# A change to a kernel

A Trainium2 kernel in raw Bass. Each change is traced through the code before it is run; then its result is given, and at the end why.

## The inputs

From the reference program:

~~~python
kernel_name = 'mk_vit_tower_d2_tok_img1024_r4_8de3d7'
~~~

The reference program's inputs, by name, type and shape:

~~~text
x: float32 [128, 3, 128, 128]
L0_tok_pixel_masks: float32 [4, 1, 168, 168]
L0_tok_conv_w: float32 [256, 3, 14, 14]
L0_tok_class_emb: float32 [256]
L0_tok_la_ln_q_g: float32 [256]
L0_tok_la_ln_q_b: float32 [256]
L0_tok_la_wq: float32 [256, 256]
L0_tok_la_ln_kv_g: float32 [256]
L0_tok_la_ln_kv_b: float32 [256]
L0_tok_la_wkv: float32 [256, 512]
L0_tok_la_proj_w: float32 [256, 256]
L0_tok_la_proj_b: float32 [256]
L0_tok_ga_ln_q_g: float32 [256]
L0_tok_ga_ln_q_b: float32 [256]
L0_tok_ga_wq: float32 [256, 256]
L0_tok_ga_ln_kv_g: float32 [256]
L0_tok_ga_ln_kv_b: float32 [256]
L0_tok_ga_wkv: float32 [256, 512]
L0_tok_ga_proj_w: float32 [256, 256]
L0_tok_ga_proj_b: float32 [256]
L0_tok_mod_w: float32 [256, 256]
L0_tok_mod_b: float32 [256]
L0_attn_Wq: float32 [256, 256]
L0_attn_bq: float32 [256]
L0_attn_Wk: float32 [256, 256]
L0_attn_bk: float32 [256]
L0_attn_Wv: float32 [256, 256]
L0_attn_bv: float32 [256]
L0_attn_Wo: float32 [256, 256]
L0_ffn_router_w: float32 [256, 8]
L0_ffn_w1: float32 [8, 256, 1024]
L0_ffn_b1: float32 [8, 1024]
L0_ffn_w2: float32 [8, 1024, 256]
L0_ffn_b2: float32 [8, 256]
L0_ffn_gamma: float32 [8, 256]
L0_ffn_beta: float32 [8, 256]
L1_attn_Wqkv: float32 [768, 256]
L1_attn_Wout: float32 [256, 256]
L1_ffn_base_W: float32 [256, 256]
L1_ffn_base_b: float32 [256]
L1_ffn_shared_A: float32 [16, 256]
L1_ffn_shared_B: float32 [256, 16]
L1_ffn_routed_A: float32 [6, 16, 256]
L1_ffn_routed_B: float32 [6, 256, 16]
L1_ffn_router_W: float32 [6, 256]
L1_ffn_router_b: float32 [6]
~~~

## The kernel

This version passes the check below. Parts that the changes do not touch are left out, as marked.

~~~python
from contextlib import ExitStack
import concourse.bass as bass
from concourse import mybir
ALU = mybir.AluOpType
ACT = mybir.ActivationFunctionType
AX = mybir.AxisListType.X
F32 = mybir.dt.float32
F32R = mybir.dt.float32r
U32 = mybir.dt.uint32
P = 128
C = 256
CH = C // P
NW = 9
NP = 9
KC = 5
KREST = 588 - 4 * P
GRP = 3
H8, DH8 = 8, 32
H16, D16 = 16, 16
T = NW + 1
QKV = 3 * C
E, FF = 8, 1024
FC = FF // P
BT = 2
NB = T // BT
BW = BT * P
PIECES = 8
E6, R16 = 6, 16
LOW = (E6 + 1) * R16
ZW = LOW + E6
NEG4 = -4.0e9
VECS = ["la_ln_q_g", "la_ln_q_b", "la_ln_kv_g", "la_ln_kv_b", "ga_ln_q_g", "ga_ln_q_b", "ga_ln_kv_g", "ga_ln_kv_b"]
LAQ, LAKV, GAQ, GAKV = 0, 4, 8, 12
ROWS = ["la_proj_b", "mod_b", "ga_proj_b", "class_emb"]
def earlier(k, cycle, slots=2):
    return slots if k >= slots else k + cycle - (k + ((cycle - 1 - k) // slots) * slots)
def vision_tower(nc, d, out):
    ctx = ExitStack()
    with ctx:
        def sb(name, shape, dt=F32, scope=None):
            return (scope or ctx).enter_context(nc.sbuf_tensor(name, shape, dt))
        sems = {}
        def sem(name):
            if name not in sems:
                sems[name] = ctx.enter_context(nc.semaphore(name))
            return sems[name]
        pair = [ctx.enter_context(nc.psum_tensor(f"banks{2 * i}", [P, 2, 512], F32)) for i in range(4)]
        def bank(i, a=0, b=C):
            return pair[i // 2][:, i % 2, a:b]
# ... lines 50 to 60 left out
        def h_at(t, n=1):
            return h[:, t * C:(t + n) * C]
# ... lines 63 to 70 left out
        x_hi = sb("x_hi", [P, NP, KC * P], F32R, tok)
# ... lines 72 to 112 left out
        a_bias = sb("a_bias", [64, QKV], F32, att)
# ... lines 114 to 192 left out
        def phase(eng, n):
            eng.drain().then_inc(sem("phase_ended"), 1)
            eng.wait_ge(sem("phase_ended"), 5 * n)
        def mm3(pe, dst, a, b, start, stop):
            pe.matmul(dst, a[0], b[0], start=start, stop=False)
            pe.matmul(dst, a[0], b[1], start=False, stop=False)
            return pe.matmul(dst, a[1], b[0], start=False, stop=stop)
        def mm_rows(pe, dst, aT, w, a, b):
            for c in range(CH):
                last = pe.matmul(dst, aT[:, c * P:(c + 1) * P], w[:, c, a:b], start=(c == 0), stop=(c == CH - 1))
            return last
        def turn(pe, dst, src):
            for c in range(CH):
                last = pe.transpose(dst[:, c * P:(c + 1) * P], src[:, c * P:(c + 1) * P], ident[:, :])
            return last
        class Chain:
            def __init__(self, eng, name):
                self.eng, self.sem, self.n = eng, sem(name), 0
            def __call__(self, ins):
                ins.then_inc(self.sem, 1)
                self.n += 1
                self.eng.wait_ge(self.sem, self.n)
        SET = {"class": 1, "attention 0": 2, "experts": 1, "attention 1": 0, "low rank": 1}
        BEFORE = {"class": 0, "attention 0": 0, "experts": 1, "attention 1": NW, "low rank": 2}
        BATCHES = [("class", 0, NW - 1), ("attention 0", 0, NW - 2), ("class", NW - 1, NW), ("attention 0", NW - 2, NW - 1),
# ... lines 218 to 220 left out
        def batch_of(which, part):
            n = [i for i, b in enumerate(BATCHES) if b[0] == which][part]
            return (NW + n,) + BATCHES[n][1:] + (SET[which],)
        def inverse_std(pool, n, a=0, b=T, i=0):
            pool.wait_ge(sem("var_made"), n + 1)
            pool.tensor_tensor(rstd[i][:, a:b], veps[i][:, a:b], mhalf[:, a:b], ALU.pow).then_inc(sem("rstd_made"), 1)
        def shift_of(dve, n, a=0, b=T, i=0):
            dve.wait_ge(sem("rstd_made"), n + 1)
            dve.scalar_tensor_tensor(out=nmr[i][:, a:b], in0=mv[i][:, a:b, 0], scalar=-1.0, in1=rstd[i][:, a:b],
                                     op0=ALU.mult, op1=ALU.mult).then_inc(sem("nmr_made"), 1)
        def tile_stats(dve, which, t, src):
            i = SET[which]
            dve.bn_stats(stats[i][:, t, :], src).then_inc(sem(f"stats_made{i}"), 1)
            dve.wait_ge(sem(f"stats_made{i}"), T * BEFORE[which] + t + 1)
            dve.tensor_copy(spare[:, 0:1], spare[:, 1:2]).then_inc(sem("spacer"), 1)
            dve.bn_aggr(mv[i][:, t, :], stats[i][:, t, :]).then_inc(sem(f"aggr_made{i}"), 1)
        def add_eps(dve, which, part):
            n, a, b, i = batch_of(which, part)
            dve.wait_ge(sem(f"aggr_made{i}"), T * BEFORE[which] + b)
            dve.tensor_scalar(veps[i][:, a:b], mv[i][:, a:b, 1], 1e-5, None, ALU.add).then_inc(sem("var_made"), 1)
        def end_stats(dve, which, part=0):
            add_eps(dve, which, part)
            shift_of(dve, *batch_of(which, part))
        def normalized_scales(act, which, part=0):
            act.wait_ge(sem("nmr_made"), batch_of(which, part)[0] + 1)
        def normalize(act, dst, src, t, i=0):
            return act.activation(dst, src, ACT.Identity, scale=rstd[i][:, t:t + 1], bias=nmr[i][:, t:t + 1])
        def affine(act, dst, src, v, name):
            for c in range(CH):
                act.activation(dst[:, c * P:(c + 1) * P], src[:, c * P:(c + 1) * P], ACT.Identity,
                               scale=vecs[:, v + c:v + c + 1], bias=vecs[:, v + 2 + c:v + 3 + c]).then_inc(sem(name), 1)
        def load_x(sp, n, g, first=False):
            if not first:
                sp.wait_ge(sem("x_lo_made"), NP * (n - 1) + GRP * g + GRP)
            a, b = GRP * g, GRP * g + GRP
# ... lines 256 to 259 left out
        def split_x_hi(act, n, k):
            act.wait_ge(sem(f"x_loaded{k // GRP}"), 32 * (n + 1))
            if n > 0:
                act.wait_ge(sem("conv_done"), NP * (n - 1) + k + 1)
            act.activation(x_hi[:, k, :], xraw[:, k].rearrange("p c b -> p (c b)"), ACT.Copy)\
               .then_inc(sem("x_hi_made"), 1)
        def split_x_lo(pool, n, k):
            pool.wait_ge(sem("x_hi_made"), NP * n + k + 1)
            pool.tensor_tensor(x_lo[:, k, :], xraw[:, k].rearrange("p c b -> p (c b)"), x_hi[:, k, :],
                               ALU.subtract).then_inc(sem("x_lo_made"), 1)
        def conv(pe, n, k):
            if n > 0 or k >= 2:
                pe.wait_ge(sem("pe_copied"), NP * n + k + 1 - earlier(k, NP))
            if k < 2 and n >= 4:
                pe.wait_ge(sem("localT_made" if k == 0 else "patch_made"), n - 3)
            pe.wait_ge(sem("x_lo_made"), NP * n + k + 1)
            for c in range(KC):
                a = [x[:, k, c * P:(c + 1) * P] for x in (x_hi, x_lo)]
                last = mm3(pe, bank(k % 2), a, (wc_hi[:, c, :], wc_lo[:, c, :]), c == 0, c == KC - 1)
            last.then_inc(sem("conv_done"), 1)
        def copy_pe(act, n, k):
            if n > 0:
                act.wait_ge(sem("xn_made"), NP * (n - 1) + k + 1)
                act.wait_ge(sem("summed"), (NP - 1) * n)
            act.wait_ge(sem("conv_done"), NP * n + k + 1)
            act.activation(pe_sb[:, k * C:(k + 1) * C], bank(k % 2), ACT.Copy).then_inc(sem("pe_copied"), 1)
        def measure(dve, n, k):
# ... lines 287 to 309 left out
        def normalize_patch(act, n, k):
            act.wait_ge(sem("nmr_made"), n + 1)
            if n > 0:
                act.wait_ge(sem("xT_done"), NP * (n - 1) + k + 1)
            normalize(act, xn[:, k * C:(k + 1) * C], pe_sb[:, k * C:(k + 1) * C], k).then_inc(sem("xn_made"), 1)
        def turn_patch(pe, n, k):
            pe.wait_ge(sem("xn_made"), NP * n + k + 1)
            if n > 0 or k >= 2:
                pe.wait_ge(sem("xg_lo_made"), NP * n + k + 1 - earlier(k, NP))
            turn(pe, bank(2 + k % 2), xn[:, k * C:(k + 1) * C]).then_inc(sem("xT_done"), 1)
        def split_xT_hi(act, n, k):
            if n > 0 or k >= 2:
                act.wait_ge(sem("kv_done"), NP * n + k + 1 - earlier(k, NP))
            act.wait_ge(sem("xT_done"), NP * n + k + 1)
            act.activation(xg_hi[:, k % 2, :], bank(2 + k % 2), ACT.Copy).then_inc(sem("xg_hi_made"), 1)
        def split_xT_lo(dve, n, k):
            dve.wait_ge(sem("xg_hi_made"), NP * n + k + 1)
            dve.tensor_tensor(xg_lo[:, k % 2, :], bank(2 + k % 2), xg_hi[:, k % 2, :], ALU.subtract)\
               .then_inc(sem("xg_lo_made"), 1)
# ... lines 329 to 333 left out
            for c in range(CH):
                a = [x[:, k % 2, c * P:(c + 1) * P] for x in (xg_hi, xg_lo)]
                last = mm3(pe, dst, a, (wkv_hi[:, c, :], wkv_lo[:, c, :]), c == 0, c == CH - 1)
            last.then_inc(sem("kv_done"), 1)
        def copy_kv(act, n, k):
            if 0 < n < NW - 1:
                act.wait_ge(sem("vprod_made"), n)
            act.wait_ge(sem("kv_done"), NP * n + k + 1)
            act.activation(kv_of(n)[:, k, :], bank(4 + k % 2, 0, 512), ACT.Copy).then_inc(sem("kv_copied"), 1)
        def normalize_red(act, n):
            act.wait_ge(sem("nmr_made"), n + 1)
            if n > 0:
                act.wait_ge(sem("redT_done"), n)
            normalize(act, redn[:, :], red[:, :], NP).then_inc(sem("redn_made"), 1)
        def turn_red(pe, n):
            pe.wait_ge(sem("redn_made"), n + 1)
            turn(pe, bank(6), redn).then_inc(sem("redT_done"), 1)
        def affine_red(act, n):
            if n > 0:
                act.wait_ge(sem("q_done"), n)
            act.wait_ge(sem("redT_done"), n + 1)
            affine(act, redT, bank(6), LAQ, "redT_made")
        def project_q(pe, n):
            pe.wait_ge(sem("redT_made"), CH * (n + 1))
            mm_rows(pe, bank(7), redT, w_q, 0, C).then_inc(sem("q_done"), 1)
        def copy_q(act, n):
            act.wait_ge(sem("q_done"), n + 1)
            if n > 0:
                act.wait_ge(sem("score_made"), n)
            act.activation(q_sb[:, :], bank(7), ACT.Copy, scale=C ** -0.5).then_inc(sem("q_made"), 1)
        def by_head(x):
            return x[:, 0:NP * H8].rearrange("p (k h) -> p h k", k=NP)
        def by_key(x, slots=NP):
            return x[:, 0:slots * H8].rearrange("p (k h) -> p k h", k=slots)
        def over_keys(x):
            return x.unsqueeze(1).broadcast_to([P, NP, H8])
        def kv_of(n):
            return a_qkv[:, :, 0:2 * C] if n == NW - 1 else kv_sb if n < NW else g_kv
        def slots_of(n):
            return NP + 1 if n < NW else NP
        def score(dve, n, parts=(0, 1, 2)):
            ns = slots_of(n)
            q, kv = (q_sb if n < NW else g_q), kv_of(n)
            if 0 in parts:
                dve.wait_ge(sem("kv_copied"), NP * (n + 1))
                dve.wait_ge(sem("q_made"), n + 1)
                if n == NW - 1:
                    dve.wait_ge(sem("kvb_made"), 2)
                dve.tensor_tensor(prod[:, 0:ns * C].rearrange("p (k c) -> p k c", k=ns), kv[:, 0:ns, 0:C],
                                  q[:, :].unsqueeze(1).broadcast_to([P, ns, C]), ALU.mult).then_inc(sem("score_link"), 1)
            if 1 in parts:
                dve.wait_ge(sem("score_link"), 4 * n + 1)
                dve.tensor_reduce(sc[:, 0:ns * H8], prod[:, 0:ns * C].rearrange("p (x d) -> p x d", d=DH8), AX, ALU.add)\
                   .then_inc(sem("score_link"), 1)
            if 2 in parts:
                dve.wait_ge(sem("score_link"), 4 * n + 2)
                links = 2
                if n < NW:
                    dve.tensor_tensor(by_key(sc), by_key(sc), over_keys(sc[:, NP * H8:]), ALU.add)\
                       .then_inc(sem("score_link"), 1)
                    dve.wait_ge(sem("score_link"), 4 * n + 3)
                    links = 3
                dve.tensor_reduce(smax[:, :], by_head(sc), AX, ALU.max).then_inc(sem("score_link"), 1)
                dve.wait_ge(sem("score_link"), 4 * n + links + 1)
                dve.tensor_tensor(by_key(sc), by_key(sc), over_keys(smax[:, :]), ALU.subtract).then_inc(sem("score_made"), 1)
        def weigh(dve, n):
            dve.wait_ge(sem("exp_made"), n + 1)
            dve.tensor_reduce(den[:, :], by_head(pr), AX, ALU.add).then_inc(sem("weigh_link"), 1)
            dve.wait_ge(sem("weigh_link"), 2 * n + 1)
            dve.reciprocal(rden[:, :], den[:, :]).then_inc(sem("weigh_link"), 1)
            dve.wait_ge(sem("weigh_link"), 2 * n + 2)
            dve.tensor_tensor(by_key(attn), by_key(pr), over_keys(rden[:, :]), ALU.mult).then_inc(sem("attn_made"), 1)
        def value_prod(pool, n):
            ns = slots_of(n)
            pool.wait_ge(sem("attn_made"), n + 1)
            kv = kv_of(n)
            pool.tensor_tensor(vprod[:, 0:ns * C].rearrange("p (k h d) -> p k h d", k=ns, d=DH8),
                               kv[:, 0:ns, C:2 * C].rearrange("p k (h d) -> p k h d", d=DH8),
                               by_key(attn, ns).unsqueeze(3).broadcast_to([P, ns, H8, DH8]), ALU.mult)\
                .then_inc(sem("vprod_made"), 1)
        def aggregate(dve, n, half):
            ns = slots_of(n)
            at = slice(half * P, (half + 1) * P)
            if half == 0:
                dve.wait_ge(sem("vprod_made"), n + 1)
                if n > 0:
                    dve.wait_ge(sem("aggT_done"), n)
            dve.tensor_reduce(agg[:, at], vprod[:, 0:ns * C].rearrange("p (k c) -> p c k", k=ns)[:, at], AX, ALU.add)\
               .then_inc(sem("agg_made"), 1)
        def exponent(act, n):
            act.wait_ge(sem("score_made"), n + 1)
            act.activation(pr[:, :], sc[:, 0:NP * H8], ACT.Exp).then_inc(sem("exp_made"), 1)
        def turn_agg(pe, n):
            pe.wait_ge(sem("agg_made"), 2 * (n + 1))
            if n < NW - 1:
                pe.wait_ge(sem("redT_made"), CH * (n + 2))
            else:
                pe.wait_ge(sem("aggT_copied"), n)
            turn(pe, bank(6), agg).then_inc(sem("aggT_done"), 1)
        def copy_aggT(act, n):
            act.wait_ge(sem("aggT_done"), n + 1)
            if n > 0:
                act.wait_ge(sem("proj_done"), n)
            act.activation(aggT[:, :], bank(6), ACT.Copy).then_inc(sem("aggT_copied"), 1)
        def project_agg(pe, n):
            pe.wait_ge(sem("aggT_copied"), n + 1)
            if n < NW - 1:
                pe.wait_ge(sem("q_made"), n + 2)
            else:
                pe.wait_ge(sem("local_made"), n)
            mm_rows(pe, bank(7), aggT, w_proj, 0, C).then_inc(sem("proj_done"), 1)
        def add_local(dve, n):
            dve.wait_ge(sem("residual_made"), n + 1)
            dve.wait_ge(sem("proj_done"), n + 1)
            dve.tensor_tensor(local[:, bass.ds(n * C, C)], bank(7), local[:, bass.ds(n * C, C)], ALU.add)\
               .then_inc(sem("local_made"), 1)
        def turn_local(pe, n, b=0):
            pe.wait_ge(sem("local_made"), n + 1)
            if b == 0:
                pe.wait_ge(sem("pe_copied"), NP * min(n + 4, NW))
            else:
                pe.wait_ge(sem("aggT_copied"), n + 1)
            turn(pe, bank(b), local[:, n * C:(n + 1) * C]).then_inc(sem("local_turned"), 1)
        def copy_localT(dve, n, b=0):
            dve.wait_ge(sem("local_turned"), n + 1)
            if n >= 2:
                dve.wait_ge(sem("mod_done"), n - 1)
            dve.tensor_copy(localT[:, n % 2, :], bank(b)).then_inc(sem("localT_made"), 1)
        def project_mod(pe, n, b=1):
            pe.wait_ge(sem("localT_made"), n + 1)
            mm_rows(pe, bank(b), localT[:, n % 2, :], w_mod, 0, C).then_inc(sem("mod_done"), 1)
        def token_out(dve, n, b=1):
            dve.wait_ge(sem("mod_done"), n + 1)
            dve.tensor_tensor(h_at(n), bank(b), rows[:, C:2 * C], ALU.add).then_inc(sem("patch_made"), 1)
            dve.wait_ge(sem("patch_made"), n + 1)
            tile_stats(dve, "attention 0", n, h_at(n))
        def round_pe(pe, n, first, last):
            if not last:
                for k in range(NP - 1):
                    conv(pe, n + 1, k)
            turn_patch(pe, n, 0)
            turn_red(pe, n)
            if not last:
                conv(pe, n + 1, NP - 1)
            for k in range(NP):
                if k + 1 < NP:
                    turn_patch(pe, n, k + 1)
                project_kv(pe, n, k)
                if k == 2:
                    project_q(pe, n)
                if not first and k == (7 if last else 4):
                    turn_agg(pe, n - 1)
                if not first and k == (8 if last else 6):
                    project_agg(pe, n - 1)
                if n >= 2 and k == 2:
                    turn_local(pe, n - 2)
                if n >= 2 and k == 6:
                    project_mod(pe, n - 2)
        EARLY = 6
        def round_act(act, n, first, last, second_last):
            normalize_red(act, n)
            for k in range(2 if last else NP):
                normalize_patch(act, n, k)
                if not last:
                    if k < NP - EARLY:
                        split_x_hi(act, n + 1, EARLY + k)
                    if k:
                        copy_pe(act, n + 1, k - 1)
                if not (first or last) and k == 5:
                    exponent(act, n - 1)
            split_xT_hi(act, n, 0)
            if not last:
                copy_pe(act, n + 1, NP - 1)
            affine_red(act, n)
            for k in range(NP):
                if last and k + 2 < NP:
                    normalize_patch(act, n, k + 2)
                if k + 1 < NP:
                    split_xT_hi(act, n, k + 1)
                if k == 3:
                    copy_q(act, n)
                if last and k == 3:
                    exponent(act, n - 1)
                if not first and k == (NP - 1 if last else 5):
                    copy_aggT(act, n - 1)
                copy_kv(act, n, k)
                if not (last or second_last) and k < EARLY:
                    split_x_hi(act, n + 2, k)
        def round_pool(pool, n, first, last, second_last):
            if not last:
                for k in range(EARLY, NP):
                    split_x_lo(pool, n + 1, k)
            if last:
                inverse_std(pool, *batch_of("class", 0))
            if not first:
                value_prod(pool, n - 1)
            if not (last or second_last):
                for k in range(3):
                    split_x_lo(pool, n + 2, k)
            if not last:
                pool.wait_ge(sem("xn_made"), NP * (n + 1))
                pool.wait_ge(sem("redn_made"), n + 1)
                inverse_std(pool, n + 1)
            if not (last or second_last):
                for k in range(3, EARLY):
                    split_x_lo(pool, n + 2, k)
        def last_round_dve(dve):
            n = NW - 1
            add_eps(dve, "class", 0)
            dve.wait_ge(sem("conv_done"), NP * NW)
            dve.tensor_copy(kv_of(n)[:, NP, :], kv_sb[:, NP, :]).then_inc(sem("kvb_made"), 1)
            split_xT_lo(dve, n, 0)
            shift_of(dve, *batch_of("class", 0))
            split_xT_lo(dve, n, 1)
            score(dve, n - 1, (0,))
            split_xT_lo(dve, n, 2)
            score(dve, n - 1, (1,))
            split_xT_lo(dve, n, 3)
            score(dve, n - 1, (2,))
            split_xT_lo(dve, n, 4)
            weigh(dve, n - 1)
            split_xT_lo(dve, n, 5)
            copy_localT(dve, n - 2)
            split_xT_lo(dve, n, 6)
            split_xT_lo(dve, n, 7)
            aggregate(dve, n - 1, 0)
            aggregate(dve, n - 1, 1)
            split_xT_lo(dve, n, 8)
            token_out(dve, n - 2)
            add_eps(dve, "attention 0", 0)
        def round_dve(dve, n, first):
            if not first:
                score(dve, n - 1)
            for k in range(NP - 1):
                measure(dve, n + 1, k)
                if not first and k == 3:
                    weigh(dve, n - 1)
            split_xT_lo(dve, n, 0)
            measure(dve, n + 1, NP - 1)
            for k in range(1, NP):
                split_xT_lo(dve, n, k)
                if not first and k in (2, 3):
                    aggregate(dve, n - 1, k - 2)
                if k == 4:
                    reduce_window(dve, n + 1)
                if n >= 2 and k == 5:
                    copy_localT(dve, n - 2)
                if k == 7:
                    shift_of(dve, n + 1)
                if not first and k == 7:
                    add_local(dve, n - 1)
                if not first and k == 8:
                    local_stats(dve, n - 1)
            if n >= 2:
                token_out(dve, n - 2)
        def local_stats(dve, n):
            dve.wait_ge(sem("local_made"), n + 1)
            tile_stats(dve, "class", n + 1, local[:, n * C:(n + 1) * C])
        def turn_g(pe, s):
            pe.wait_ge(sem("ga_xn_made"), s + 1)
            if s >= 2:
                pe.wait_ge(sem("gnT_made"), CH * (s - 1))
            if s == NW:
                pe.wait_ge(sem("localT_made"), NW)
            dst = bank(6) if s == NW else bank(2 + s % 2)
            turn(pe, dst, redn[:, :] if s == 0 else xn[:, (s - 1) * C:s * C]).then_inc(sem("ga_turned"), 1)
        def project_g(pe, s):
            pe.wait_ge(sem("gnT_made"), CH * (s + 1))
            if s == 0:
                pe.wait_ge(sem("kv_copied"), NP * NW)
                mm_rows(pe, bank(4), gnT[:, 0, :], w_gq, 0, C).then_inc(sem("q_done"), 1)
                return
            if s == 2:
                pe.wait_ge(sem("q_made"), NW + 1)
            elif s == NW:
                pe.wait_ge(sem("patch_made"), NW)
            elif s >= 3:
                pe.wait_ge(sem("kv_copied"), NP * NW + s - 2)
            dst = bank(7, 0, 2 * C) if s == NW else bank(4 + s % 2, 0, 2 * C)
            mm_rows(pe, dst, gnT[:, s % 2, :], w_gkv, 0, 2 * C).then_inc(sem("kv_done"), 1)
        def pe_end(pe):
            turn_g(pe, 0)
            for s in range(NW):
                if s + 1 < NW:
                    turn_g(pe, s + 1)
                project_g(pe, s)
                if s == 2:
                    turn_local(pe, NW - 2)
                if s == 4:
                    project_mod(pe, NW - 2)
            pe.wait_ge(sem("patch_made"), NW - 1)
            pe.wait_ge(sem("kv_copied"), NP * NW + NW - 1)
            pe_start_attention(pe, 0)
            def meanwhile(half_tile):
                if half_tile == 0:
                    turn_agg(pe, NW - 1)
                if half_tile == 1:
                    project_agg(pe, NW - 1)
                if half_tile == 2:
# ... lines 633 to 653 left out
        def norm_g(act, s):
            normalize(act, xn[:, (s - 1) * C:s * C], local[:, (s - 1) * C:s * C], s, 1).then_inc(sem("ga_xn_made"), 1)
# ... lines 656 to 662 left out
        def copy_gkv(act, s):
            act.wait_ge(sem("kv_done"), NP * NW + s)
            act.activation(g_kv[:, s - 1, :], bank(7, 0, 2 * C) if s == NW else bank(4 + s % 2, 0, 2 * C), ACT.Copy)\
               .then_inc(sem("kv_copied"), 1)
# ... lines 667 to 772 left out
        ENDS = {"qkv_made": 2 * T, "s_made": 2, "exp_made": 2, "p_made": 2}
        HALF = T // 2
        VALUES_ON_POOL = (0, 2, 4, 6, 8)
        SUMS_ON_DVE = (1, 3, 5, 9)
        def seen(layer, name, count):
            return count + layer * ENDS.get(name, T)
        def keys(layer, t):
            return T if layer == 0 else t + 1
        def score_jobs(layer, t):
            jobs = [("row", t + 1, t in (2, 5) if layer == 0 else t % 2 == 1)]
            if layer == 0 and t:
                jobs.append(("column", t, True))
            return jobs
        SUMS_ON_PE = {(T - 3, "column"): 6, (T - 2, "column"): 0}
        def summed_on_pe(layer, t, kind):
            return layer == 0 and (t, kind) in SUMS_ON_PE
        def pool_jobs(layer):
            return [(t, kind, n) for t in range(T) for kind, n, pooled in score_jobs(layer, t) if pooled]
        def used_count(layer, i):
            done = pool_jobs(0) * layer + pool_jobs(layer)[:i + 1]
            return len(done) - sum(summed_on_pe(0, t, kind) for t, kind, _ in (pool_jobs(0) if layer else done))
        def of_query(x, t, n):
            return x[:, t * T * H16:(t * T + n) * H16]
        def score_products(eng, kind, t, n, slot):
            first, second = (C, 0) if kind == "row" else (0, C)
            return eng.tensor_tensor(slot[:, 0:n * C].rearrange("p (s c) -> p s c", s=n), a_qkv[:, 0:n, first:first + C],
                                     a_qkv[:, t, second:second + C].unsqueeze(1).broadcast_to([P, n, C]), ALU.mult)
        def score_place(kind, t, n):
            s4 = a_s[:, :].rearrange("p (t s h) -> p t s h", t=T, s=T)
            return s4[:, t, 0:n, :] if kind == "row" else s4[:, 0:n, t, :]
# ... lines 803 to 808 left out
        def half_scores(x, layer, g):
            nk = HALF if layer == 1 and g == 0 else T
            return x[:, :].rearrange("p (t s h) -> p t s h", t=T, s=T)[:, g * HALF:(g + 1) * HALF, 0:nk, :]
        VALUES_ON_DVE = [t for t in range(T) if t not in VALUES_ON_POOL]
        def value_slot(t):
            if t in VALUES_ON_POOL:
                return a_prod[:, 2 + VALUES_ON_POOL.index(t) % 2, :]
            return a_prod[:, VALUES_ON_DVE.index(t) % 2, :]
        def wait_value_slot(eng, layer, t):
            mine = VALUES_ON_POOL if t in VALUES_ON_POOL else VALUES_ON_DVE
            i = mine.index(t)
            if i >= 2:
                eng.wait_ge(sem("a_o_turned"), seen(layer, "o_turned", mine[i - 2] + 1))
        def pool_scores(pool, layer, first, last):
            jobs = pool_jobs(layer)
            for i, (t, kind, n) in enumerate(jobs):
                if first <= t < last:
                    pool.wait_ge(sem("a_qkv_made"), seen(layer, "qkv_made", 2 * t + 1))
                    if i >= 2 and summed_on_pe(layer, *jobs[i - 2][:2]):
# ... lines 828 to 853 left out
        def copy_sums(act):
            for i, (t, kind) in enumerate(SUMS_ON_PE):
                act.wait_ge(sem("a_summed"), i + 1)
                act.activation(score_place(kind, t, t), bank(SUMS_ON_PE[t, kind], 0, t * H16)
                               .rearrange("p (s h) -> p s h", s=t), ACT.Copy).then_inc(sem("a_sums_copied"), 1)
        def pe_start_attention(pe, layer):
            if layer == 0:
                pe.wait_ge(sem("a_w_loaded"), 80)
# ... lines 862 to 864 left out
        def turn_x(pe, layer, t):
            pe.wait_ge(sem("a_xn_made"), seen(layer, "xn_made", t + 1))
            if t >= 2:
                pe.wait_ge(sem("a_xT_made"), seen(layer, "xT_made", t - 1))
            turn(pe, bank(t % 2), a_xn[:, t % 2, :]).then_inc(sem("a_turned"), 1)
# ... lines 870 to 908 left out
            def project_o(t):
                pe.wait_ge(sem("a_oT_made"), seen(layer, "oT_made", t + 1))
                if t >= 2:
                    pe.wait_ge(sem("a_h_made"), seen(layer, "h_made", t - 1))
                mm_rows(pe, bank(6 + t % 2), a_oT[:, t % 2, :], wo, 0, C).then_inc(sem("a_o_done"), 1)
# ... lines 914 to 918 left out
        def norm_x(act, layer, t):
            if t >= 2:
                act.wait_ge(sem("a_turned"), seen(layer, "turned", t - 1))
            normalize(act, a_xn[:, t % 2, :], h_at(t), t, SET[f"attention {layer}"]).then_inc(sem("a_xn_made"), 1)
        def copy_xT(act, layer, t):
            act.wait_ge(sem("a_turned"), seen(layer, "turned", t + 1))
            if t >= 2:
                act.wait_ge(sem("a_qkv_done"), seen(layer, "qkv_done", t - 1))
            act.activation(a_xT[:, t % 2, :], bank(t % 2), ACT.Copy).then_inc(sem("a_xT_made"), 1)
        def copy_qkv(act, layer, t):
            act.wait_ge(sem("a_qkv_done"), seen(layer, "qkv_done", t + 1))
            act.activation(a_qkv[:, t, 0:2 * C], bank(2 + t % 2, 0, 2 * C), ACT.Copy).then_inc(sem("a_qkv_made"), 1)
            act.activation(a_qkv[:, t, 2 * C:3 * C], bank(4 + t % 2), ACT.Copy).then_inc(sem("a_qkv_made"), 1)
# ... lines 932 to 955 left out
            dve.wait_ge(sem("a_w_loaded"), 80)
# ... lines 957 to 960 left out
        def clip(dve, link, layer, kind, t, n):
            if layer == 1:
                st = score_place(kind, t, n)
                link(dve.tensor_scalar(st, st, -40.0, 40.0, ALU.max, ALU.min))
        def add_up(dve, kind, t, n, slot):
            return dve.tensor_reduce(score_place(kind, t, n), slot[:, 0:n * C].rearrange(
                "p (s h d) -> p s h d", s=n, d=D16), AX, ALU.add)
# ... lines 968 to 992 left out
            def half(x, g):
                return x[:, g * HALF * H16:(g + 1) * HALF * H16].rearrange("p (t h) -> p t h", t=HALF)
            def over_s(x, g, nk):
                return half(x, g).unsqueeze(2).broadcast_to([P, HALF, nk, H16])
# ... lines 997 to 1029 left out
        def add_o(dve, layer, t):
            dve.wait_ge(sem("a_o_done"), seen(layer, "o_done", t + 1))
            dve.tensor_tensor(h_at(t), bank(6 + t % 2), h_at(t), ALU.add).then_inc(sem("a_h_made"), 1)
            dve.wait_ge(sem("a_h_made"), seen(layer, "h_made", t + 1))
            tile_stats(dve, "experts" if layer == 0 else "low rank", t, h_at(t))
# ... lines 1035 to 1048 left out
        STEPS = 2 * NB * FC
        LAG = 3
        START = {"gelu_made": 2, "hid_made": 2, "down_made": FC, "res_made": 2, "gm_made": 2}
        def made(name, count):
            return count + START.get(name, 0)
        def where(j):
            par, r = divmod(j, NB * FC)
            b, fc = divmod(r, FC)
            return par, b, fc, par * NB + b
        def turn_bank(t):
            return bank((0, 1, 4, 5)[t % 4])
        def pe_experts(pe):
            pe.wait_ge(sem("moe_small_loaded"), 32)
            def turn_x2(t):
                pe.wait_ge(sem("x2_made"), t + 1)
                if t >= 4:
                    pe.wait_ge(sem("x2T_made"), t - 3)
                turn(pe, turn_bank(t), x2[:, t * C:(t + 1) * C]).then_inc(sem("x2_turned"), 1)
# ... lines 1067 to 1123 left out
        def load_expert(sp, e):
            rows_of = slice(e * P, (e + 1) * P)
            sp.dma_start(w1raw[e % 2][:, :], d["w1"][rows_of, :]).then_inc(sem(f"w_loaded{e % 2}"), 16)
            sp.dma_start(w2raw[e % 2][:, :], d["w2"][rows_of, :]).then_inc(sem(f"w_loaded{e % 2}"), 16)
# ... lines 1128 to 1133 left out
        def piece(j):
            r = j % (NB * FC)
            return r // 4 if r % 4 == 2 and r // 4 < PIECES else None
        def weight_piece(par, i):
            n = CH * FF * 2 // PIECES
            a = (i % 4) * n
            return [x[par][:, a:a + n] for x in ((w1raw, w1_hi, w1_lo) if i < 4 else (w2raw, w2_hi, w2_lo))]
# ... lines 1141 to 1156 left out
            def norm(t):
                if t == T - BT:
                    normalized_scales(act, "experts", 1)
                normalize(act, x2[:, t * C:(t + 1) * C], h_at(t), t, 1).then_inc(sem("x2_made"), 1)
# ... lines 1161 to 1170 left out
            def copy_gT(b):
                act.wait_ge(sem("g_turned"), b + 1)
                act.activation(gT[:, BT * b:BT * b + BT, :], bank(6, 0, 2 * C)[0:E, :]
                               .rearrange("e (u c) -> e u c", u=BT)[:, :, 0:P], ACT.Copy).then_inc(sem("gT_made"), 1)
# ... lines 1175 to 1202 left out
            def block_scale(ep, blk):
                pool.wait_ge(sem("bvar_made"), 2 * NB * ep + blk + 1)
                pool.tensor_tensor(brs[:, :], bve[:, :], mhalf[:, 0:BT], ALU.pow).then_inc(sem("brstd_made"), 1)
# ... lines 1206 to 1240 left out
            def copy_logits(t):
                dve.wait_ge(sem("lg_done"), t + 1)
                dve.tensor_copy(lg[:, t, :], bank(2 + t % 2, 0, E)).then_inc(sem("lg_made"), 1)
# ... lines 1244 to 1297 left out
                    dve.tensor_scalar(nr[:, blk % 2, u * C:(u + 1) * C], res[:, u * C:(u + 1) * C], bmv[:, u, 0:1],
                                      bsc[:, u:u + 1], ALU.subtract, ALU.mult).then_inc(sem("nr_made"), 1)
                dve.wait_ge(sem("nr_made"), BT * (n + 1))
            def add_beta(b):
                dve.wait_ge(sem("beta_done"), b + 1)
                dve.tensor_tensor(h_at(BT * b, BT), bank(7, 0, BT * C), h_at(BT * b, BT), ALU.add).then_inc(sem("beta_added"), 1)
            def finished(b):
                dve.wait_ge(sem("y_added"), NB * (E - 1) + b + 1)
                for t in range(BT * b, BT * b + BT):
                    tile_stats(dve, "attention 1", t, h_at(t))
            for g in range(E // 2 * STEPS):
                ep, j = divmod(g, STEPS)
                par, b, fc, blk = where(j)
                split_hidden(ep, j)
                if g >= FC and fc == 3:
                    block_stats(*divmod(g // FC - 1, 2 * NB))
                if g >= FC and fc == 5:
                    block_normalize(*divmod(g // FC - 1, 2 * NB))
                if g < NB * FC and fc == 7:
                    add_beta(b)
                if 2 * ep + par == E - 1 and b >= 2 and fc == 6:
                    finished(b - 2)
            block_stats(*divmod(E * NB - 1, 2 * NB))
            finished(NB - 2)
            add_eps(dve, "attention 1", 0)
            block_normalize(*divmod(E * NB - 1, 2 * NB))
            shift_of(dve, *batch_of("attention 1", 0))
            finished(NB - 1)
            end_stats(dve, "attention 1", 1)
        def out_bank(t, n=1):
            b = (4, 5, 6, 7, 2)[t // 2]
            return bank(b, t % 2 * C, (t % 2 + n) * C)
        def pe_lora(pe):
            pe.wait_ge(sem("z_loaded"), 64)
            def turn_z(t):
                pe.wait_ge(sem("z_xn_made"), t + 1)
                if t >= 4:
                    pe.wait_ge(sem("z_xT_made"), t - 3)
                turn(pe, turn_bank(t), z_xn[:, t % 4, :]).then_inc(sem("z_turned"), 1)
            turn_z(0)
            turn_z(1)
            for t in range(T):
                if t + 2 < T:
                    turn_z(t + 2)
                pe.wait_ge(sem("z_xT_made"), t + 1)
                if t >= 2:
                    pe.wait_ge(sem("z_made"), t - 1)
                mm_rows(pe, bank(2 + t % 2, 0, ZW), z_xT[:, t, :], z_w, 0, ZW).then_inc(sem("z_done"), 1)
            pe.wait_ge(sem("z_made"), T)
            for t in range(T):
                for c in range(CH):
                    pe.matmul(out_bank(t), z_xT[:, t, c * P:(c + 1) * P], z_base[:, c, :],
                              start=(c == 0 and t % 2 == 0), stop=False)
            for t in range(T + 1):
                if t < T:
                    pe.wait_ge(sem("z_s_made"), 2 * (t + 1))
                    if t >= 2:
                        pe.wait_ge(sem("z_sT_made"), t - 1)
                    pe.transpose(bank(t % 2, 0, P)[0:LOW, :], z_s[:, t, :], ident[:, :]).then_inc(sem("z_s_turned"), 1)
                if t:
                    pe.wait_ge(sem("z_sT_made"), t)
                    pe.matmul(out_bank(t - 1), z_sT[0:LOW, (t - 1) % 2, :], z_b[:, :], start=False, stop=(t % 2 == 0))\
                      .then_inc(sem("z_out_done"), 1)
        def act_lora(act):
            normalized_scales(act, "low rank", 0)
            def norm(t):
                if t == T - BT:
                    normalized_scales(act, "low rank", 1)
                if t >= 4:
                    act.wait_ge(sem("z_turned"), t - 3)
                normalize(act, z_xn[:, t % 4, :], h_at(t), t, 1).then_inc(sem("z_xn_made"), 1)
            for t in range(3):
                norm(t)
            for t in range(T):
                if t + 3 < T:
                    norm(t + 3)
                act.wait_ge(sem("z_turned"), t + 1)
                act.activation(z_xT[:, t, :], turn_bank(t), ACT.Copy).then_inc(sem("z_xT_made"), 1)
            act.wait_ge(sem("z_l_made"), 1)
            act.activation(z_p[:, :, :], z_l[:, :, :], ACT.Exp).then_inc(sem("z_exp_made"), 1)
            for t in range(T):
                act.wait_ge(sem("z_s_turned"), t + 1)
                if t >= 2:
                    act.wait_ge(sem("z_out_done"), t - 1)
                act.activation(z_sT[0:LOW, t % 2, :], bank(t % 2, 0, P)[0:LOW, :], ACT.Copy).then_inc(sem("z_sT_made"), 1)
        def dve_lora(dve):
            link = Chain(dve, "z_link")
            dve.wait_ge(sem("z_loaded"), 64)
            link(dve.memset(z_g[:, :, :], -1.0))
            for t in range(T):
                dve.wait_ge(sem("z_done"), t + 1)
                dve.tensor_copy(z[:, t, :], bank(2 + t % 2, 0, ZW)).then_inc(sem("z_made"), 1)
                dve.tensor_tensor(h_at(t), h_at(t), z_rows[:, 0:C], ALU.add).then_inc(sem("z_h_made"), 1)
            dve.wait_ge(sem("z_made"), T)
            over = lambda x, n: x[:, :].unsqueeze(2).broadcast_to([P, T, n])
            link(dve.tensor_tensor(z_l[:, :, :], z[:, :, LOW:ZW],
                                   z_rows[:, C:C + E6].unsqueeze(1).broadcast_to([P, T, E6]), ALU.add))
            link(dve.tensor_reduce(z_max[:, :], z_l[:, :, :], AX, ALU.max))
            dve.tensor_tensor(z_l[:, :, :], z_l[:, :, :], over(z_max, E6), ALU.subtract).then_inc(sem("z_l_made"), 1)
            dve.wait_ge(sem("z_exp_made"), 1)
            link(dve.tensor_reduce(z_sum[:, :], z_p[:, :, :], AX, ALU.add))
            link(dve.reciprocal(z_rec[:, :], z_sum[:, :]))
            link(dve.tensor_tensor(z_g[:, :, 0:E6], z_p[:, :, :], over(z_rec, E6), ALU.mult))
            top_two(dve, link, z_g, z_top, z_topi, z_topf, T)
            link(dve.tensor_reduce(z_sum[:, :], z_top[:, :, 0:2], AX, ALU.add))
            link(dve.tensor_scalar(z_sum[:, :], z_sum[:, :], 1e-6, None, ALU.add))
            link(dve.reciprocal(z_rec[:, :], z_sum[:, :]))
            link(dve.tensor_tensor(z_tw[:, :, :], z_top[:, :, 0:2], over(z_rec, 2), ALU.mult))
            spread(dve, link, z_topf, z_tw, z_hot, z_sw, E6)
            for t in range(T):
                dve.tensor_copy(z_s[:, t, 0:R16], z[:, t, 0:R16]).then_inc(sem("z_s_made"), 1)
                dve.tensor_tensor(z_s[:, t, R16:LOW].rearrange("p (e r) -> p e r", e=E6),
                                  z[:, t, R16:LOW].rearrange("p (e r) -> p e r", e=E6),
                                  z_sw[:, t, :].unsqueeze(2).broadcast_to([P, E6, R16]), ALU.mult)\
                   .then_inc(sem("z_s_made"), 1)
            dve.wait_ge(sem("z_h_made"), T)
            for t in range(0, T, 2):
                dve.wait_ge(sem("z_out_done"), t + 2)
                dve.tensor_tensor(z_o[:, t:t + 2, :], out_bank(t, 2), h_at(t, 2), ALU.add).then_inc(sem("z_out_made"), 1)
        @block.sync
        def _(sp):
            sp.dma_start(wc_raw[:, 0:4, :], d["conv_main"].rearrange("p (c n) -> p c n", c=4)).then_inc(sem("wc_loaded"), 16)
            sp.wait_ge(sem("pads_zeroed"), 2)
            sp.dma_start(wc_raw[0:KREST, 4, :], d["conv_rest"]).then_inc(sem("wc_loaded"), 16)
            for g in range(NP // GRP):
                load_x(sp, 0, g, first=True)
            two = lambda name: d[name].rearrange("(c p) n -> p c n", p=P)
            sp.dma_start(wkv_raw[:, :, :], two("la_wkv")).then_inc(sem("wkv_loaded"), 16)
            sp.dma_start(vecs[:, :], d["vecs"]).then_inc(sem("wkv_loaded"), 16)
            sp.dma_start(rows[:, :], d["rows"].broadcast_to([P, len(ROWS) * C])).then_inc(sem("wkv_loaded"), 16)
            for dst, name in ((w_q, "la_wq"), (w_proj, "la_proj_w"), (w_mod, "mod_w"), (w_gq, "ga_wq"),
                              (w_gkv, "ga_wkv"), (w_gproj, "ga_proj_w")):
                sp.dma_start(dst[:, :, :], two(name)).then_inc(sem("tok_w_loaded"), 16)
            with sp.Fori(1, NW) as n:
                for g in range(NP // GRP):
                    load_x(sp, n, g)
            sp.wait_ge(sem("x_lo_made"), NP * NW)
            for layer in range(2):
                sp.dma_start(a_w[layer][:, :, :], two(f"qkv_w{layer}")).then_inc(sem("a_w_loaded"), 16)
                sp.dma_start(a_wo[layer][:, :, :], two(f"o_w{layer}")).then_inc(sem("a_w_loaded"), 16)
            sp.dma_start(a_bias[:, :], d["qkv_b"].broadcast_to([64, QKV])).then_inc(sem("a_w_loaded"), 16)
            phase(sp, 1)
            sp.wait_ge(sem("a_s_made"), 2)
            for e in range(2):
                load_expert(sp, e)
            sp.dma_start(w_rt[:, :, :], two("router_w")).then_inc(sem("moe_small_loaded"), 16)
            sp.dma_start(beta[:, :], d["beta"]).then_inc(sem("moe_small_loaded"), 16)
            for e in range(2):
                load_vectors(sp, e)
            phase(sp, 2)
            for e in range(2, E):
                sp.wait_ge(sem("w_lo_made"), PIECES * (e - 1))
                load_expert(sp, e)
                sp.wait_ge(sem("y_added"), NB * (e - 1))
                load_vectors(sp, e)
            phase(sp, 3)
            sp.dma_start(z_w[:, :, :], two("z_w")).then_inc(sem("z_loaded"), 16)
            sp.dma_start(z_b[:, :], d["z_b"]).then_inc(sem("z_loaded"), 16)
            sp.dma_start(z_base[:, :, :], two("base_w")).then_inc(sem("z_loaded"), 16)
            sp.dma_start(z_rows[:, :], d["z_rows"].broadcast_to([P, C + E6])).then_inc(sem("z_loaded"), 16)
            phase(sp, 4)
            for i in range(T // 2):
                sp.wait_ge(sem("z_out_made"), i + 1)
                sp.dma_start(out[:, 2 * i:2 * i + 2, :], z_o[:, 2 * i:2 * i + 2, :]).then_inc(sem("stored"), 16)
            sp.wait_ge(sem("stored"), 16 * (T // 2))
        @block.gpsimd
        def _(pool):
            pool.memset(ident[:, :], 0.0).then_inc(sem("ident_zeroed"), 1)
            pool.memset(mhalf[:, :], -0.5).then_inc(sem("consts_made"), 1)
            pool.memset(xraw[:, :, 4, :], 0.0).then_inc(sem("pads_zeroed"), 1)
            pool.wait_ge(sem("ident_zeroed"), 1)
            pool.affine_select(out=ident[:, :], in_=ident[:, :], compare_op=ALU.not_equal, fill=1.0,
                               base=0, pattern=[[-1, P]], channel_multiplier=1).then_inc(sem("consts_made"), 1)
            pool.iota(iota[:, :], pattern=[[1, 8]], base=0, channel_multiplier=0,
                      allow_small_or_imprecise_dtypes=True).then_inc(sem("consts_made"), 1)
            for k in range(NP):
                split_x_lo(pool, 0, k)
            pool.wait_ge(sem("consts_made"), 1)
            inverse_std(pool, 0)
            for k in range(EARLY):
                split_x_lo(pool, 1, k)
            round_pool(pool, 0, True, False, False)
            for n in range(1, NW - 2):
                round_pool(pool, n, False, False, False)
            round_pool(pool, NW - 2, False, False, True)
            round_pool(pool, NW - 1, False, True, False)
            pool_end(pool)
            phase(pool, 1)
            pool_attention(pool, 0)
            phase(pool, 2)
            pool_experts(pool)
            phase(pool, 3)
            pool_attention(pool, 1)
            phase(pool, 4)
        @block.tensor
        def _(pe):
            pe.wait_ge(sem("consts_made"), 3)
            pe.wait_ge(sem("wc_made"), 2)
            for k in range(NP):
                conv(pe, 0, k)
            pe.wait_ge(sem("bias_columns"), CH)
            mm_rows(pe, bank(4, 0, 2 * C), aggT, wkv_raw, 0, 2 * C).then_inc(sem("kvb_done"), 1)
            pe.wait_ge(sem("wkv_lo_made"), CH)
            pe.wait_ge(sem("kvb_made"), 1)
            pe.wait_ge(sem("tok_w_loaded"), 96)
            round_pe(pe, 0, True, False)
            for n in range(1, NW - 1):
                round_pe(pe, n, False, False)
            round_pe(pe, NW - 1, False, True)
            pe_end(pe)
            phase(pe, 1)
            pe_attention(pe, 0)
            phase(pe, 2)
            pe_experts(pe)
            phase(pe, 3)
            pe_attention(pe, 1)
            phase(pe, 4)
            pe_lora(pe)
        @block.scalar
        def _(act):
            act.wait_ge(sem("wc_loaded"), 32)
            act.activation(wc_hi[:, :, :], wc_raw[:, :, :], ACT.Copy).then_inc(sem("wc_made"), 1)
            for k in range(NP):
                split_x_hi(act, 0, k)
                if k >= 2:
                    copy_pe(act, 0, k - 2)
            for k in (NP - 2, NP - 1):
                copy_pe(act, 0, k)
            for k in range(EARLY):
                split_x_hi(act, 1, k)
            act.wait_ge(sem("wkv_scaled"), 2)
            for c in range(CH):
                act.activation(wkv_hi[:, c, :], wkv_raw[:, c, :], ACT.Copy).then_inc(sem("wkv_hi_made"), 1)
            round_act(act, 0, True, False, False)
            for n in range(1, NW - 2):
                round_act(act, n, False, False, False)
            round_act(act, NW - 2, False, False, True)
            round_act(act, NW - 1, False, True, False)
            act_end(act)
            phase(act, 1)
            act_attention(act, 0)
            phase(act, 2)
            act_experts(act)
            phase(act, 3)
            act_attention(act, 1)
            phase(act, 4)
            act_lora(act)
        @block.vector
        def _(dve):
            dve.memset(wc_raw[:, 4, :], 0.0).then_inc(sem("pads_zeroed"), 1)
            dve.memset(spare[:, :], 0.0).then_inc(sem("ones_made"), 1)
            dve.memset(attn[:, NP * H8:], 1.0).then_inc(sem("ones_made"), 1)
            dve.wait_ge(sem("wc_made"), 1)
            dve.tensor_tensor(wc_lo[:, :, :], wc_raw[:, :, :], wc_hi[:, :, :], ALU.subtract).then_inc(sem("wc_made"), 1)
            dve.memset(pick[:, :].bitcast(F32), 0.0).then_inc(sem("ones_made"), 1)
            dve.wait_ge(sem("ones_made"), 3)
            for row in (0, 32):
                dve.memset(pick[row:row + 1, :].bitcast(F32), 1.0).then_inc(sem("ones_made"), 1)
            dve.wait_ge(sem("wkv_loaded"), 48)
            for c in range(CH):
                dve.tensor_copy(aggT[:, c * P:(c + 1) * P], vecs[:, LAKV + 2 + c:LAKV + 3 + c].broadcast_to([P, P]))\
                   .then_inc(sem("bias_columns"), 1)
            for k in range(NP):
                measure(dve, 0, k)
            reduce_window(dve, 0)
            dve.wait_ge(sem("kvb_done"), 1)
            dve.tensor_copy(kv_sb[:, NP, :], bank(4, 0, 2 * C)).then_inc(sem("kvb_made"), 1)
            dve.wait_ge(sem("kvb_made"), 1)
            for c in range(CH):
                dve.tensor_scalar(wkv_raw[:, c, :], wkv_raw[:, c, :], vecs[:, LAKV + c:LAKV + c + 1], None, ALU.mult)\
                   .then_inc(sem("wkv_scaled"), 1)
            shift_of(dve, 0)
            dve.wait_ge(sem("wkv_hi_made"), CH)
            for c in range(CH):
                dve.tensor_tensor(wkv_lo[:, c, :], wkv_raw[:, c, :], wkv_hi[:, c, :], ALU.subtract)\
                   .then_inc(sem("wkv_lo_made"), 1)
            tile_stats(dve, "class", 0, rows[:, 3 * C:4 * C])
            round_dve(dve, 0, True)
            for n in range(1, NW - 1):
                round_dve(dve, n, False)
            last_round_dve(dve)
            link = Chain(dve, "a0_link")
            dve_end(dve, link)
            phase(dve, 1)
            dve_attention(dve, 0, link)
            phase(dve, 2)
            dve_experts(dve)
            phase(dve, 3)
            dve_attention(dve, 1, Chain(dve, "a1_link"))
            phase(dve, 4)
            dve_lora(dve)
def kernel(**inputs):
    import numpy as np
    import concourse.bacc as bacc
    from concourse.bass_utils import run_bass_kernel_spmd
    a = {k: np.asarray(v) for k, v in inputs.items()}
    cat, tidy = np.concatenate, np.ascontiguousarray
    tok = lambda name: a["L0_tok_" + name]
    x = a["x"][:, :, :126, :126].reshape(P, 3, 3, 3, 14, 3, 3, 14).transpose(2, 5, 1, 4, 7, 3, 6, 0)
    x = x.reshape(NW, 588, NP, P)
    conv = tok("conv_w").reshape(C, 588).T
    arrays = {
        "x_main": x[:, :512].reshape(NW, 4, P, NP, P).transpose(0, 2, 3, 1, 4).reshape(NW * P, NP * 512),
        "x_rest": x[:, 512:].reshape(NW * KREST, NP * P),
        "conv_main": conv[:512].reshape(4, P, C).transpose(1, 0, 2).reshape(P, 4 * C),
        "conv_rest": conv[512:],
        "vecs": np.stack([tok(n) for n in VECS]).reshape(len(VECS), CH, P).transpose(2, 0, 1).reshape(P, -1),
        "rows": cat([tok(n) for n in ROWS])[None],
        "la_wq": tok("la_wq"), "la_wkv": tok("la_wkv"), "la_proj_w": tok("la_proj_w"),
        "ga_wq": tok("ga_wq"), "ga_wkv": tok("ga_wkv"), "ga_proj_w": tok("ga_proj_w"), "mod_w": tok("mod_w"),
        "qkv_w0": cat([a["L0_attn_" + n].T for n in ("Wq", "Wk", "Wv")], axis=1),
        "qkv_b": cat([a["L0_attn_" + n] for n in ("bq", "bk", "bv")])[None],
        "o_w0": a["L0_attn_Wo"].T,
        "qkv_w1": a["L1_attn_Wqkv"].T, "o_w1": a["L1_attn_Wout"].T,
        "router_w": a["L0_ffn_router_w"],
        "w1": a["L0_ffn_w1"].reshape(E, CH, P, FF).transpose(0, 2, 1, 3).reshape(E * P, CH * FF),
        "w2": a["L0_ffn_w2"].reshape(E, FC, P, C).transpose(0, 2, 1, 3).reshape(E * P, FC * C),
        "b1": a["L0_ffn_b1"].reshape(E * FC, P).T,
        "b2": a["L0_ffn_b2"].reshape(1, E * C), "gamma": a["L0_ffn_gamma"].reshape(1, E * C),
        "beta": a["L0_ffn_beta"],
        "z_w": cat([a["L1_ffn_shared_A"], a["L1_ffn_routed_A"].reshape(E6 * R16, C), a["L1_ffn_router_W"]]).T,
        "z_b": cat([a["L1_ffn_shared_B"].T, a["L1_ffn_routed_B"].transpose(0, 2, 1).reshape(E6 * R16, C)]),
        "z_rows": cat([a["L1_ffn_base_b"], a["L1_ffn_router_b"]])[None],
        "base_w": a["L1_ffn_base_W"].T,
    }
    nc = bacc.Bacc("TRN2", target_bir_lowering=False, num_devices=1)
    feed, d = {}, {}
    for name, value in arrays.items():
        feed[f"in_{name}"] = tidy(value)
        d[name] = nc.dram_tensor(f"in_{name}", value.shape, F32, kind="ExternalInput").ap()
    out = nc.dram_tensor("out_h", (P, T, C), F32, kind="ExternalOutput").ap()
    vision_tower(nc, d, out)
    return run_bass_kernel_spmd(nc, [feed], core_ids=[0]).results[0]["out_h"]
~~~

## The check

Each version is built for the chip and then run in the instruction-level simulator with its race detector on. The run must end, and the outputs must be finite and agree with the reference within bounds. A version can fail by a data race, a semaphore race, a deadlock, NaN or inf, wrong values, a read of memory that it has not written, or a refusal by the build. The simulator fills memory that was never written with NaN and refuses most reads of bytes that still belong to an earlier tile. The race detector takes semaphore waits and drains, with what follows from them, as order. Queue order serves between TensorE's matmuls and transposes, except in the row-tile case below; on another engine it does not order a compute instruction's write after an earlier compute instruction's read, whatever the distance. It also counts as data races, when nothing orders them, two engines on one PSUM bank and 32-partition quadrant, reads included; two matmuls from different row tiles of one tiling mode into one bank and quadrant; and two Pool instructions in which different Q7 cores both read or both write the same 16 partitions, the cores being counted from each operand's start partition. A wait on an engine's compute instruction covers its earlier compute instructions. Most reads of SBUF or PSUM bytes last written under another tensor's name are refused, padding included.

## Change 1, to the kernel above

~~~diff
--- before.py
+++ after.py
@@ -471,6 +471,10 @@
             if not last:
                 for k in range(NP - 1):
                     conv(pe, n + 1, k)
+            if first:
+                pe.wait_ge(sem("wkv_lo_made"), CH)
+                pe.wait_ge(sem("kvb_made"), 1)
+                pe.wait_ge(sem("tok_w_loaded"), 96)
             turn_patch(pe, n, 0)
             turn_red(pe, n)
             if not last:
@@ -489,7 +493,7 @@
                     turn_local(pe, n - 2)
                 if n >= 2 and k == 6:
                     project_mod(pe, n - 2)
-        EARLY = 6
+        EARLY = 7
         def round_act(act, n, first, last, second_last):
             normalize_red(act, n)
             for k in range(2 if last else NP):
@@ -1473,8 +1477,10 @@
             for k in range(NP):
                 split_x_lo(pool, 0, k)
             pool.wait_ge(sem("consts_made"), 1)
+            for k in range(2):
+                split_x_lo(pool, 1, k)
             inverse_std(pool, 0)
-            for k in range(EARLY):
+            for k in range(2, EARLY):
                 split_x_lo(pool, 1, k)
             round_pool(pool, 0, True, False, False)
             for n in range(1, NW - 2):
@@ -1497,9 +1503,6 @@
                 conv(pe, 0, k)
             pe.wait_ge(sem("bias_columns"), CH)
             mm_rows(pe, bank(4, 0, 2 * C), aggT, wkv_raw, 0, 2 * C).then_inc(sem("kvb_done"), 1)
-            pe.wait_ge(sem("wkv_lo_made"), CH)
-            pe.wait_ge(sem("kvb_made"), 1)
-            pe.wait_ge(sem("tok_w_loaded"), 96)
             round_pe(pe, 0, True, False)
             for n in range(1, NW - 1):
                 round_pe(pe, n, False, False)
~~~

### Trace

1. Hunks in order.
   - H1: `round_pe` gains, when `first`, waits `wkv_lo_made` >= 2, `kvb_made` >= 1 and `tok_w_loaded` >= 96, after conv(1, 0..7) and before `turn_patch(pe, 0, 0)`.
   - H2: `EARLY` goes 6 to 7. It moves one chunk of `split_x_hi` on ACT and of `split_x_lo` on Pool into the earlier round; xraw, x_hi, x_lo, `x_hi_made` and `x_lo_made` are involved.
   - H3: Pool prologue puts `split_x_lo(1, 0..1)` before `inverse_std(pool, 0)`, then 2..6.
   - H4: the three PE waits leave the spot before `round_pe(pe, 0, True, False)`.

2. H1 and H4, operands. What runs between the old and new place of the waits is conv(1, 0..7). It reads x_hi, x_lo, wc_hi and wc_lo, and writes `bank(k % 2)`, banks 0 and 1. The guarded data include wkv_lo (first read by `project_kv(0,0)`), bank 4 (read by `dve.tensor_copy(kv_sb[:, NP, :], bank(4, 0, 2 * C))`, next written by `project_kv(0,0)`), and w_q, w_proj and w_mod (first read by `project_q` at k=2 or later). `turn_patch`, `turn_red` and `project_kv` all stand after the new waits, so each consumer keeps its guard.

3. Does conv(1,k) lose an order over banks 0 and 1 that the removed waits gave through DVE? earlier(0,9) = 9-8 = 1, so conv(1,0) waits `pe_copied` >= 9, covering copy_pe(0,8) from bank 0. earlier(1,9) = 10-7 = 3, so conv(1,1) waits >= 8, covering copy_pe(0,7) from bank 1. conv(1,2) waits >= 10. Each also waits `x_lo_made` >= 9+k+1. wc_lo and wc_hi are held by `wc_made` >= 2 at the top.
   The body of `measure` is left out. If it read the banks, the DVE order would now be missing for conv(1,0). The printed steady code lets conv(1,2) overwrite bank 0 on the ACT copy alone, with no DVE count, while copy_pe guards pe_sb with `summed`; that fits a `measure` that reads pe_sb. The rest is on an unseen line.

4. Can PE now hang in conv(1, 2..7) while DVE or ACT needs it? copy_pe(1,0) waits `xn_made` >= 1, `summed` >= 8 and `conv_done` >= 10.
   - `xn_made` needs `nmr_made` >= 1, from `shift_of(dve, 0)`.
   - That needs `rstd_made` >= 1 and, before it on DVE, `kvb_done` >= 1, which PE posts before `round_pe`.
   - DVE's later wait `wkv_hi_made` >= 2 is met by ACT ahead of `round_act(0)`, and ACT's wait `wkv_scaled` >= 2 is met by DVE before `shift_of`.
   - `wkv_lo_made` then follows with no PE work beyond the kvb product.
   No ring. `kvb_made` goes to 2 only in `last_round_dve`, far after PE passed >= 1, so that wait has a single possible increment.

5. H3: can Pool stall at split_x_lo(1,0)? It waits `x_hi_made` >= 10. ACT issues split_x_hi(1,0) after copy_pe(0,8), under `x_loaded0` >= 64 and `conv_done` >= 1. The load needs `x_lo_made` >= 3. Nothing there depends on `rstd_made`. Index 1 is alike with 11. inverse_std(0) therefore runs late but runs. Its `consts_made` >= 1 wait still stands before it.
   Write of x_lo[:,0] over conv(0,0)'s read: `conv_done` >= 1 is waited on by ACT before x_hi is rewritten, and Pool waits on that x_hi increment. Pool's own older write is on the same chain. All operands start at partition 0, so each Q7 core keeps its own 16 partitions.

6. H2, count order. ACT prologue makes (0,0..8) and (1,0..6), giving `x_hi_made` = 16. Round 0 first loop: NP-EARLY = 2, so (1,7) and (1,8), giving 18; then (2,0..6) in the second loop. Pool: (0,0..8), (1,0..1), (1,2..6), then `range(EARLY, NP)` = 7,8, then (2,0..2), then (2,3..6). The sequences match. Round 7 (`second_last`) makes (8,7) and (8,8) and nothing further; round 8 makes none. Total is 81, as `sp.wait_ge(sem("x_lo_made"), NP * NW)` needs.

7. H2, chunk 6 is in load group 2, while the old early chunks 0..5 were only in groups 0 and 1. Does this close a ring? split_x_hi(1,6) waits `x_loaded2` >= 64. load_x(1,2) waits `x_lo_made` >= 9, and Pool reaches 9 before anything new. Its `conv_done` >= 7 comes from PE's first nine convs.
   Middle trip, round n=3: ACT at k=6 runs split_x_hi(5,6), needing load_x(5,2), hence `x_lo_made` >= 45, all of trip 4. Pool does (4,7) and (4,8) first in round 3, and their x_hi came in ACT's first loop at k=0,1. No value_prod or inverse_std stands in front. The `conv_done` >= 43 wait concerns conv(4,6), issued at the head of round_pe(3). Closed.
   Last such trip, round 6: split (8,6) needs `x_lo_made` >= 72, given by (7,8) at the head of Pool round 6.

8. Does Pool's longer tail block `inverse_std(n+1)`? It still stands after (n+2,2) and before (n+2,3), so `shift_of(dve, n+1)` at k=7 does not depend on chunk 6. Pool's next value_prod follows (n+2,6), (n+2,7) and (n+2,8). In round n+1, ACT makes 7 and 8 at k=0,1, after normalize_patch(n+1,0..1), whose `nmr_made` >= n+2 came in the previous DVE round. `exponent(act, n-1)` at k=5 precedes the attn need. No ring.

9. xraw reuse by DMA: each load waits on x_lo_made for its whole group, and x_lo waits on x_hi, so both readers are finished. Each `x_loaded` threshold is reached only by the completed pair of DMAs, since the next pair is issued after ACT passed the wait.
   `x_lo_made` = 81 now implies slightly less: (8,8) is split at k=1, before copy_pe(8,0), where before it followed it. The attention weight loads sit behind that count, and their placement is on a left-out line. That count never covered all of conv(8), so they can share space only with data finished by then, such as xraw. The DVE write to a_qkv keeps its own `conv_done` >= 81 wait.

10. Forecast. No printed dependency is broken. The riskiest new access is conv(1,0) writing bank 0 while DVE may still be in the first window, closed by the `pe_copied` >= 9 wait; next is the read of group 2 for chunk 6, closed by `x_loaded2` and Pool's leading splits. Residual doubt lies in the unseen `measure` and in the memory placement. The version is expected to pass.

Verdict before the run: it passes the check (chance of passing: 88 in 100).

### Result

The version failed with a data race.

~~~text
RaceCondition: Single-core race (core 0)
WRITE(a_bias) without proper synchronization with prior op READ(x_hi) which is PE instruction #1660, but this WRITE is only synchronized with PE instructions through #1658. The current op is SDMA packets on HWDGE queue of SP (qSPDynamicHW) engines 0,1,2,3,4,5,6,7,8,9,10,11,12,13,14,15 (#69 on engine 0).
Prior Instruction I-3169 :  PE Matmult out=[dt.float32@banks0_set:[[1024, 128], [1, 256]]] in=[dt.float32r@wc_lo_set:[[1280, 128], [1, 256]], dt.float32r@x_hi_set:[[5760, 128], [1, 128]]] start_tensor_calc=False stop_tensor_calc=False tile_size=(128, 128) tile_position=(0, 0) 
Current Instruction I-129 :  SP DMACopy out=[dt.float32@a_bias_set:[[768, 64], [1, 768]]] in=[dt.float32@in_qkv_b_set:[[0, 64], [1, 768]]] queue=qSPDynamicHW mode=Copy oob_is_err=True cce_op=AluOpType.bypass single_packet=False ant_dge_precooked=False  update:S[a_w_loaded]+=16
~~~

## Trying a fix

The message sets the SP load of `a_bias`, ordered after PE only through #1658, against the `x_hi` read in PE #1660. Counting the printed PE code, round 6 ends at #1658, so #1660 is the second matmul of conv(8,0), on `x_hi` and `wc_lo`. SP waits only for `x_lo_made` >= 81. With `EARLY = 6`, ACT split (8,8) at k=2, after copy_pe(8,0) had waited for `conv_done` >= 73. `EARLY = 7` moves that split to k=1, ahead of copy_pe(8,0), so 81 no longer covers conv(8,0). Step 9 noted this slackening but dismissed it. `a_bias` likely shares bytes with chunk 0 of `x_hi`. SP needs a PE wait before its attention loads; `conv_done` >= 81 there covers every conv read and all five loads, and keeps `EARLY = 7`.

~~~diff
--- before.py
+++ after.py
@@ -1437,4 +1437,5 @@
                     load_x(sp, n, g)
             sp.wait_ge(sem("x_lo_made"), NP * NW)
+            sp.wait_ge(sem("conv_done"), NP * NW)
             for layer in range(2):
                 sp.dma_start(a_w[layer][:, :, :], two(f"qkv_w{layer}")).then_inc(sem("a_w_loaded"), 16)
~~~

The last conv posts count 81 of `conv_done`, so all reads of `x_hi` and `x_lo` precede the five loads. PE reaches conv(8,8) in round 7 without the attention weights, whose printed waiters come after the rounds, so no ring forms, and no printed line raises `conv_done` past 81. The risk is a second fault hidden behind this one, such as a left-out writer of attention memory that leaned on the old ACT order. Chance of passing: 91 in 100.

The patched version passed the check.

The run confirms that the added `conv_done` wait removes the race with `EARLY = 7` and every hunk of change 1 kept; the patched version was not run on a chip. It adds more order than the reported race needs: `conv_done` >= 73 before `a_bias` would restore the old order after conv(8,0), though that narrower wait was not run. The lines that place `a_bias` are left out; that it shares bytes with `x_hi` is known from the message, and that the read lies in chunk 0 from the count of the PE code. Waiting for 81 ahead of all five loads gives up their overlap with the last convs. No hunk was tested alone.

## Why change 1 failed

The rule is the message's: a write needs order after an earlier read of the same bytes, whatever tensor name each uses. The Trainium skill's architecture page says that engines synchronise only through semaphores and calls unsynced access to one memory a real hazard.

Before the change ACT's program order protected these lines: the final `x_lo_made` increment stood behind copy_pe(8,0). On a chip the DMA could overwrite x_hi before the matmul reads it.

The trace in hindsight. Step 9 went wrong. It saw the very change, "(8,8) is split at k=1, before copy_pe(8,0), where before it followed it", then argued "That count never covered all of conv(8), so they can share space only with data finished by then, such as xraw". The count had covered conv(8,0), so chunk 0 of x_hi was also finished by then and could be shared. The step took the lost edge to be unused.

The printed code gave a warning. x_hi is declared in scope `tok` and a_bias in scope `att`. `last_round_dve` waits for `conv_done` >= 81 before it writes a_qkv, a sign that attention storage may lie over what conv still reads. The a_bias DMA had no such wait; the patched version gives it one.

Step 10's "No printed dependency is broken" is therefore false, though its doubt about memory placement pointed at the right place. Step 5 checked the rewrites of x_hi and x_lo under their own names, not a write under another name. The count order in step 6 holds, but matching totals do not show what the final count still implies.

To carry over. When a split or copy is moved earlier in an engine's stream, recompute what every wait on its counts still implies, and check for each write into a later scope's storage that the waits before it still cover the last accesses to the old tensor's bytes.
